# A change to a kernel

A Trainium2 kernel in raw Bass. Each change is traced through the code before it is run; then its result is given, and at the end why.

## The inputs

From the reference program:

~~~python
kernel_name = 'mk_dlrm_tower_d1_rec_r8_5f7763'
~~~

The reference program's inputs, by name, type and shape:

~~~text
r_dense: float32 [512, 128]
ids: int32 [512, 26]
tbl_0: float32 [125000, 128]
tbl_1: float32 [12500, 128]
tbl_2: float32 [1000, 128]
tbl_3: float32 [12500, 128]
tbl_4: float32 [1000, 128]
tbl_5: float32 [12500, 128]
tbl_6: float32 [12500, 128]
tbl_7: float32 [12500, 128]
tbl_8: float32 [1000, 128]
tbl_9: float32 [1000, 128]
tbl_10: float32 [12500, 128]
tbl_11: float32 [12500, 128]
tbl_12: float32 [12500, 128]
tbl_13: float32 [12500, 128]
tbl_14: float32 [1000, 128]
tbl_15: float32 [1000, 128]
tbl_16: float32 [1250, 128]
tbl_17: float32 [1250, 128]
tbl_18: float32 [1250, 128]
tbl_19: float32 [1000, 128]
tbl_20: float32 [1000, 128]
tbl_21: float32 [1250, 128]
tbl_22: float32 [1000, 128]
tbl_23: float32 [1000, 128]
tbl_24: float32 [1000, 128]
tbl_25: float32 [1000, 128]
W_top1: float32 [479, 512]
b_top1: float32 [512]
W_top2: float32 [512, 256]
b_top2: float32 [256]
W_top3: float32 [256, 1]
~~~

## The kernel

This version passes the check below.

~~~python
import concourse.bass as bass
from concourse import mybir
from contextlib import ExitStack
BATCH = 512
TABLES = 26
DIM = 128
VECTORS = TABLES + 1
HIDDEN1, HIDDEN2 = 512, 256
PAIRS = VECTORS * (VECTORS - 1) // 2
TILE = 128
TILES = BATCH // TILE
LAST = TILES - 1
QUADS = 4
QUAD = 32
GROUPS = TILE // QUADS
HALF = GROUPS // 2
SLABS = 3
FOLDED = SLABS * QUADS
K1 = SLABS + 1
CHUNKS1, CHUNKS2 = HIDDEN1 // 128, HIDDEN2 // 128
ROWS = [125000, 12500, 1000, 12500, 1000, 12500, 12500, 12500, 1000, 1000, 12500, 12500, 12500, 12500,
        1000, 1000, 1250, 1250, 1250, 1000, 1000, 1250, 1000, 1000, 1000, 1000]
LOOKUPS = 12
LOOK_GROUPS = [(0, 1), (2, 3), (4, 5), (6, 7), (8, 9), (10, 11)]
NGROUPS = len(LOOK_GROUPS)
LATE = list(LOOK_GROUPS[-1])
LOOKED_UP = [f for f in range(TABLES) if ROWS[f] == min(ROWS)][:LOOKUPS]
GATHERED = [f for f in range(TABLES) if f not in LOOKED_UP]
NG = len(GATHERED)
assert [i for g in LOOK_GROUPS for i in g] == list(range(LOOKUPS))
WARM_UP = 34
CHUNKS = 8
HALF_TABLE = CHUNKS // 2
PIECE = 2
TABLE_PARTS = min(ROWS) // CHUNKS
LOADED_PARTS = 128
PADDING = (LOADED_PARTS - TABLE_PARTS) * CHUNKS
ONEHOT_RING = 10
TABLE_RING = 3
ROW_TILES = 2
SET = 4
FIRST_TABLES = GATHERED + [LOOKED_UP[i] for i in LATE]
LOOK_COLUMN = [12, 13, 14, 1, 2, 3, 4, 5, 6, 7, 10, 11]
SET_COLUMN = [15, 19, 23, 8]
TWICE = [0, 12, 1, 2, 14]
GRAM_ROWS = list(range(VECTORS)) + TWICE
assert len(GRAM_ROWS) == QUAD
ORDER = [0] * VECTORS
for i, column in enumerate(LOOK_COLUMN):
    ORDER[column] = LOOKED_UP[i] + 1
for g, f in enumerate(GATHERED):
    ORDER[SET_COLUMN[g // SET] + g % SET] = f + 1
assert sorted(ORDER) == list(range(VECTORS))
CHOICES = [(VECTORS - FOLDED, FOLDED), (0, FOLDED), (FOLDED, VECTORS - 2 * FOLDED)]
LEFT_OUT = [(QUAD - 1, c) for c in range(QUADS - 1, FOLDED, QUADS)]
def assign_pairs():
    cells = {}
    for r, n in enumerate(GRAM_ROWS):
        for k, (first, width) in enumerate(CHOICES):
            for c in range(width):
                if first + c != n and (r, c) not in LEFT_OUT:
                    cells.setdefault((min(n, first + c), max(n, first + c)), []).append((r, c, k))
    taken = {}
    def give(pair, seen):
        for r, c, k in cells[pair]:
            if (r, c) not in seen:
                seen.add((r, c))
                if (r, c) not in taken or give(taken[r, c][0], seen):
                    taken[r, c] = (pair, k)
                    return True
        return False
    for pair in sorted(cells):
        assert give(pair, set())
    assert len(taken) == PAIRS
    return taken
def tile_tables(t):
    return FIRST_TABLES if t == 0 else GATHERED
def tile_set(t, k):
    n = len(tile_tables(t))
    return list(range(SET * k, min(SET * k + SET, n)))
NSETS = -(-NG // SET)
assert NSETS == -(-len(FIRST_TABLES) // SET)
W1_SPACING, W1_FROM, W2_FROM = 2, CHUNKS * 3 + 4, CHUNKS * 4 + 6
PLACES = 2
def tables_before(g):
    return sum(len(members) for members in LOOK_GROUPS[:g])
def high_pieces(g, c=CHUNKS):
    return -(-c // PIECE) if g == 0 else CHUNKS // PIECE + g
def low_pieces(g, c=CHUNKS):
    return CHUNKS // PIECE * g + -(-c // PIECE)
def place(i):
    return (i // 2) % 2, i % 2
def first_sample(g):
    return TILE if g == NGROUPS - 1 else 0
def turned_item(t, k):
    return 1 + t * NSETS + k
KEPT_TILE0 = tables_before(NGROUPS - 2) + 2
KEPT_TILE1 = KEPT_TILE0 + 4
KEPT_ALL = KEPT_TILE1 + 2
def slab_rows(s):
    return QUAD - 1 if s == QUADS - 1 else QUAD
def build(nc, dense, ids, lookup_ids, row_ids, tables, stacked, w1, w2, b2, w3, choose, y):
    fp32, fp32r, i32 = mybir.dt.float32, mybir.dt.float32r, mybir.dt.int32
    ALU = mybir.AluOpType
    ACT = mybir.ActivationFunctionType
    with ExitStack() as ctx:
        def sb(name, shape, dt=fp32):
            return ctx.enter_context(nc.sbuf_tensor(name, shape, dt))
        def ps(name, shape):
            return ctx.enter_context(nc.psum_tensor(name, shape, fp32))
        def sem(name):
            return ctx.enter_context(nc.semaphore(name))
        identity = sb("identity", [128, 128])
        ids_all = sb("ids_all", [TILE, len(LATE) + TILES * NG], i32)
        dense_rows = sb("dense_rows", [TILE, TILES, DIM])
        row_ids_sb = sb("row_ids_sb", [TABLE_PARTS, CHUNKS])
        table_sb = [sb(f"table_sb{i}", [LOADED_PARTS, 2, CHUNKS, DIM]) for i in range(TABLE_RING)]
        ids_sb = [sb(f"ids_sb{i}", [LOADED_PARTS, 2, BATCH], i32) for i in range(2)]
        high = [sb(f"high{i}", [TABLE_PARTS, 2, CHUNKS, DIM], fp32r) for i in range(2)]
        low = [sb(f"low{i}", [TABLE_PARTS, 2, CHUNKS, DIM], fp32r) for i in range(2)]
        onehot = sb("onehot", [TABLE_PARTS, ONEHOT_RING, 2, BATCH], fp32r)
        rows = sb("rows", [TILE, ROW_TILES, len(FIRST_TABLES), DIM])
        dense_t = sb("dense_t", [DIM, BATCH])
        vectors = sb("vectors", [DIM, BATCH, QUAD])
        pairs = [sb(f"pairs{i}", [128, SLABS, TILE]) for i in range(2)]
        choose_sb = sb("choose_sb", [128, 2 * FOLDED], i32)
        w1_sb = sb("w1_sb", [128, K1, HIDDEN1])
        w2_sb = sb("w2_sb", [128, CHUNKS1, HIDDEN2])
        b2_sb = sb("b2_sb", [128, CHUNKS2])
        w3_sb = sb("w3_sb", [128, CHUNKS2])
        assert FOLDED * GROUPS <= CHUNKS1 * DIM and TILE == DIM
        h1 = [table_sb[0][:, i, 0:CHUNKS1, :] for i in range(2)]
        h2 = table_sb[0][:, 0, CHUNKS1:CHUNKS1 + CHUNKS2, :]
        y_sb = table_sb[0][0:1, 1, CHUNKS1:2 * CHUNKS1, :].rearrange("p c d -> p (c d)")
        folded = [table_sb[1][:, i, 0:CHUNKS1, :].rearrange("p c d -> p (c d)")[:, 0:FOLDED * GROUPS]
                  .rearrange("p (c g) -> p c g", g=GROUPS) for i in range(2)]
        turned = [ps(f"turned{i}", [DIM, SET, TILE]) for i in range(2)]
        gram = ps("gram", [128, 2, HALF, 32])
        kept_ps = [ps(f"kept_ps{i}", [DIM, BATCH]) for i in range(4)]
        assert place(LOOKUPS - 1) == (1, 1)
        h1_ps = [kept_ps[0], kept_ps[1]]
        y_ps = kept_ps[2]
        h2_ps = kept_ps[3]
        layer1_last_ps = [turned[0][:, 0, :], turned[1][:, 0, :], h1_ps[1][:, 0:TILE], h1_ps[0][:, 0:TILE]]
        y_last_ps = gram[:, 1].rearrange("p g c -> p (g c)")[0:1, 0:TILE]
        layer2_last_ps = [gram[:, 0].rearrange("p g c -> p (g c)")[:, 0:TILE], h2_ps[:, 0:TILE]]
        s_ids = sem("s_ids")
        s_dense = sem("s_dense")
        s_mask = sem("s_mask")
        s_w1 = sem("s_w1")
        s_w2 = sem("s_w2")
        s_b2 = sem("s_b2")
        s_w3 = sem("s_w3")
        s_out = sem("s_out")
        s_gathered = [[sem(f"s_gathered{t}_{k}") for k in range(NSETS)] for t in range(TILES)]
        s_identity = sem("s_identity")
        s_pairs_init = sem("s_pairs_init")
        s_row_ids = sem("s_row_ids")
        s_first_tables = [sem(f"s_first_tables{h}") for h in range(2)]
        s_table = [sem(f"s_table{p}") for p in range(NGROUPS)]
        s_lookup_ids = [sem(f"s_lookup_ids{p}") for p in range(NGROUPS)]
        s_high = sem("s_high")
        s_low = sem("s_low")
        s_onehot = sem("s_onehot")
        s_onehot_read = sem("s_onehot_read")
        s_kept_act = sem("s_kept_act")
        s_turned = sem("s_turned")
        s_vec = sem("s_vec")
        s_gram = sem("s_gram")
        s_chosen = sem("s_chosen")
        s_folded = sem("s_folded")
        s_pairs_act = sem("s_pairs_act")
        s_pairs_dve = sem("s_pairs_dve")
        s_h1_ps = sem("s_h1_ps")
        s_h1 = sem("s_h1")
        s_h2_ps = sem("s_h2_ps")
        s_h2 = sem("s_h2")
        s_y_ps = sem("s_y_ps")
        s_y = sem("s_y")
        block = ctx.enter_context(nc.Block())
        def broadcast_ids(g):
            members = LOOK_GROUPS[g]
            a, n = members[0], len(members)
            slot, at = place(a)
            return ids_sb[slot][:, at:at + n, :], lookup_ids[a:a + n, :].partition_broadcast(LOADED_PARTS)
        def table_place(g):
            a, n = LOOK_GROUPS[g][0], len(LOOK_GROUPS[g])
            return table_sb[(a // 2) % TABLE_RING][0:TABLE_PARTS, a % 2:a % 2 + n]
        def high_place(g):
            a, n = LOOK_GROUPS[g][0], len(LOOK_GROUPS[g])
            return high[place(a)[0]][:, a % 2:a % 2 + n]
        def low_place(g):
            a, n = LOOK_GROUPS[g][0], len(LOOK_GROUPS[g])
            return low[place(a)[0]][:, a % 2:a % 2 + n]
        def bank(i):
            return kept_ps[2 * place(i)[0] + place(i)[1]]
        @block.sync
        def _(sp):
            def load_ids(g):
                if g >= PLACES:
                    sp.wait_ge(s_onehot, CHUNKS * (g - 1))
                to, source = broadcast_ids(g)
                sp.dma_start(to, source).then_inc(s_lookup_ids[g], 16)
            def load_tables(g):
                if g >= TABLE_RING:
                    sp.wait_ge(s_low, low_pieces(g - 3))
                for i in LOOK_GROUPS[g]:
                    r = i * min(ROWS)
                    sp.dma_start(table_sb[(i // 2) % TABLE_RING][:, i % 2],
                                 stacked[r:r + LOADED_PARTS * CHUNKS, :].rearrange("(p c) d -> p c d", c=CHUNKS))\
                      .then_inc(s_table[g], 16)
            def load_first_half_tables(h):
                a, b = h * HALF_TABLE, h * HALF_TABLE + HALF_TABLE
                for i in LOOK_GROUPS[0]:
                    r = i * min(ROWS)
                    sp.dma_start(table_sb[0][:, i, a:b],
                                 stacked[r:r + LOADED_PARTS * CHUNKS, :].rearrange("(p c) d -> p c d", c=CHUNKS)[:, a:b])\
                      .then_inc(s_first_tables[h], 16)
            sp.dma_start(ids_all[:], ids).then_inc(s_ids, 16)
            load_first_half_tables(0)
            load_first_half_tables(1)
            load_ids(1)
            load_tables(1)
            sp.dma_start(dense_rows[:], dense.rearrange("(j p) d -> p j d", p=TILE)).then_inc(s_dense, 16)
            for g in range(2, NGROUPS):
                load_tables(g)
                load_ids(g)
            sp.dma_start(choose_sb[:], choose).then_inc(s_mask, 16)
            for k in range(K1):
                sp.wait_ge(s_onehot_read, W1_FROM + W1_SPACING * k)
                sp.dma_start(w1_sb[:, k, :], w1[:, k, :]).then_inc(s_w1, 16)
            sp.wait_ge(s_onehot_read, W2_FROM)
            sp.dma_start(w2_sb[:], w2.rearrange("(k p) n -> p k n", p=128)).then_inc(s_w2, 16)
            sp.dma_start(b2_sb[:], b2).then_inc(s_b2, 16)
            sp.dma_start(w3_sb[:], w3).then_inc(s_w3, 16)
            sp.wait_ge(s_y, 2)
            sp.dma_start(y.rearrange("b o -> o b"), y_sb[:]).then_inc(s_out, 16)
            sp.wait_ge(s_out, 16)
        @block.gpsimd
        def _(pool):
            pool.memset(identity[:], 0.0).then_inc(s_identity, 1)
            pool.wait_ge(s_identity, 1)
            pool.affine_select(out=identity[:], in_=identity[:], compare_op=ALU.not_equal, fill=1.0, base=0,
                               pattern=[[-1, 128]], channel_multiplier=1).then_inc(s_identity, 1)
            pool.wait_ge(s_ids, 16)
            for t in range(TILES):
                first_id = 0 if t == 0 else len(LATE) + t * NG
                for k in range(NSETS):
                    if t >= ROW_TILES:
                        pool.wait_ge(s_turned, turned_item(t - ROW_TILES, k) + 1)
                    for g in tile_set(t, k):
                        pool.indirect_dma_start(rows[:, t % ROW_TILES, g, :], None, tables[tile_tables(t)[g]],
                                                bass.IndirectOffsetOnAxis(ids_all[:, first_id + g:first_id + g + 1], 0))\
                            .then_inc(s_gathered[t][k], 16)
        @block.tensor
        def _(pe):
            def turn_dense():
                pe.wait_ge(s_dense, 16)
                for j in range(TILES):
                    last = pe.transpose(turned[0][:, j, :], dense_rows[:, j, :], identity[:])
                last.then_inc(s_turned, 1)
            def turn(t, k):
                n = turned_item(t, k)
                pe.wait_ge(s_gathered[t][k], 16 * len(tile_set(t, k)))
                if n >= 2:
                    pe.wait_ge(s_vec, n - 1)
                for i, g in enumerate(tile_set(t, k)):
                    last = pe.transpose(turned[n % 2][:, i, :], rows[:, t % ROW_TILES, g, :], identity[:])
                last.then_inc(s_turned, 1)
            def look_ready(g):
                if g >= PLACES:
                    pe.wait_ge(s_kept_act, tables_before(g - 1))
                if g > 0:
                    pe.wait_ge(s_high, high_pieces(g))
            def look_high(g, c):
                n, first = CHUNKS * g + c, first_sample(g)
                if g == 0 and c % PIECE == 0:
                    pe.wait_ge(s_high, high_pieces(g, c + 1))
                pe.wait_ge(s_onehot, n + 1)
                for j, i in enumerate(LOOK_GROUPS[g]):
                    slot, at = place(i)
                    pe.matmul(bank(i)[:, first:], high[slot][:, at, c, :], onehot[:, n % ONEHOT_RING, j, first:],
                              start=(c == 0), stop=False)
            def look_low(g, c):
                n, first = CHUNKS * g + c, first_sample(g)
                pe.wait_ge(s_low, low_pieces(g, c + 1))
                for j, i in enumerate(LOOK_GROUPS[g]):
                    slot, at = place(i)
                    last = pe.matmul(bank(i)[:, first:], low[slot][:, at, c, :], onehot[:, n % ONEHOT_RING, j, first:],
                                     start=False, stop=(c == CHUNKS - 1))
                last.then_inc(s_onehot_read, 1)
            def look(g, a, b):
                if a == 0:
                    look_ready(g)
                for c in range(a, b):
                    look_high(g, c)
                    look_low(g, c)
            def gram_half(t, h):
                if h == 0:
                    pe.wait_ge(s_vec, turned_item(t, NSETS - 1) + 1)
                if t >= 1:
                    pe.wait_ge(s_folded, 2 * t + (h - 1))
                for g in range(HALF):
                    for q in range(QUADS):
                        v = vectors[:, t * TILE + q * GROUPS + h * HALF + g, :]
                        last = pe.matmul(gram[q * QUAD:q * QUAD + QUAD, h, g, 0:VECTORS], v, v[:, 0:VECTORS],
                                         start=True, stop=True)
                last.then_inc(s_gram, 1)
            def layer1_out(t, c):
                return layer1_last_ps[c] if t == LAST else h1_ps[t % 2][:, c * TILE:c * TILE + TILE]
            def layer1_dense(t):
                if t >= 2:
                    pe.wait_ge(s_h1, t - 1)
                for c in range(CHUNKS1):
                    pe.matmul(layer1_out(t, c), w1_sb[:, SLABS, c * 128:c * 128 + 128],
                              dense_t[:, t * TILE:t * TILE + TILE], start=(c == 0), stop=False)
            def layer1_dense_last(a, b):
                pe.wait_ge(s_h1, LAST if b == CHUNKS1 else LAST - 1)
                for c in range(a, b):
                    pe.matmul(layer1_out(LAST, c), w1_sb[:, SLABS, c * 128:c * 128 + 128],
                              dense_t[:, LAST * TILE:LAST * TILE + TILE], start=True, stop=False)
            def layer1_pairs(t, a, b):
                if a == 0:
                    pe.wait_ge(s_pairs_act, t + 1)
                    pe.wait_ge(s_pairs_dve, t + 1)
                for c in range(a, b):
                    for k in range(SLABS):
                        ends_bank = (c, k) == (CHUNKS1 - 1, SLABS - 1)
                        last = pe.matmul(layer1_out(t, c), w1_sb[:, k, c * 128:c * 128 + 128], pairs[t % 2][:, k, :],
                                         start=False, stop=ends_bank)
                if b == CHUNKS1:
                    last.then_inc(s_h1_ps, 1)
            def layer2(t, a, b):
                if a == 0:
                    pe.wait_ge(s_h1, t + 1)
                    if t >= 1:
                        pe.wait_ge(s_h2, t)
                for c in range(a, b):
                    for k in range(CHUNKS1):
                        last = pe.matmul(h2_ps[:, c * TILE:c * TILE + TILE], w2_sb[:, k, c * 128:c * 128 + 128],
                                         h1[t % 2][:, k, :], start=(k == 0), stop=(k == CHUNKS1 - 1))
                if b == CHUNKS2:
                    last.then_inc(s_h2_ps, 1)
            def layer3(t):
                pe.wait_ge(s_h2, t + 1)
                for k in range(CHUNKS2):
                    last = pe.matmul(y_ps[0:1, t * TILE:t * TILE + TILE], w3_sb[:, k:k + 1], h2[:, k, :],
                                     start=(k == 0), stop=(k == CHUNKS2 - 1))
                last.then_inc(s_y_ps, 1)
            def layers_last():
                t = LAST
                pe.wait_ge(s_pairs_act, t + 2)
                pe.wait_ge(s_pairs_dve, t + 2)
                for c in range(CHUNKS1):
                    for k in range(SLABS):
                        last = pe.matmul(layer1_out(t, c), w1_sb[:, k, c * 128:c * 128 + 128], pairs[t % 2][:, k, :],
                                         start=False, stop=(k == SLABS - 1))
                    last.then_inc(s_h1_ps, 1)
                    if c == 1:
                        layer3(t - 1)
                for c in range(CHUNKS2):
                    for k in range(CHUNKS1):
                        if c == 0:
                            pe.wait_ge(s_h1, t + (k + 1))
                        last = pe.matmul(layer2_last_ps[c], w2_sb[:, k, c * 128:c * 128 + 128], h1[t % 2][:, k, :],
                                         start=(k == 0), stop=(k == CHUNKS1 - 1))
                    last.then_inc(s_h2_ps, 1)
                for k in range(CHUNKS2):
                    pe.wait_ge(s_h2, t + (k + 1))
                    last = pe.matmul(y_last_ps, w3_sb[:, k:k + 1], h2[:, k, :], start=(k == 0), stop=(k == CHUNKS2 - 1))
                last.then_inc(s_y_ps, 1)
            pe.wait_ge(s_identity, 2)
            for j in range(WARM_UP):
                pe.transpose(turned[1][:, j % SET, :], identity[:], identity[:])
            look(0, 0, 8)
            turn_dense()
            look(1, 0, 4)
            turn(0, 0)
            look(1, 4, 8)
            turn(0, 1)
            look(2, 0, 4)
            turn(0, 2)
            look(2, 4, 8)
            turn(0, 3)
            look(3, 0, 8)
            turn(1, 0)
            look(4, 0, 4)
            turn(1, 1)
            look(4, 4, 8)
            turn(1, 2)
            g = NGROUPS - 1
            look(g, 0, 2)
            pe.wait_ge(s_kept_act, KEPT_TILE0)
            gram_half(0, 0)
            look(g, 2, 5)
            turn(1, 3)
            gram_half(0, 1)
            look(g, 5, 8)
            turn(2, 0)
            pe.wait_ge(s_w1, 16 * K1)
            pe.wait_ge(s_kept_act, KEPT_TILE1)
            layer1_dense(0)
            gram_half(1, 0)
            turn(2, 1)
            layer1_dense(1)
            layer1_pairs(0, 0, 2)
            gram_half(1, 1)
            layer1_pairs(0, 2, 4)
            turn(2, 2)
            turn(2, 3)
            pe.wait_ge(s_kept_act, KEPT_ALL)
            pe.wait_ge(s_w2, 16)
            pe.wait_ge(s_w3, 16)
            layer2(0, 0, 2)
            gram_half(2, 0)
            layer1_pairs(1, 0, 2)
            layer3(0)
            layer1_dense(2)
            gram_half(2, 1)
            layer1_pairs(1, 2, 4)
            turn(3, 0)
            layer2(1, 0, 2)
            turn(3, 1)
            layer3(1)
            layer1_pairs(2, 0, 2)
            turn(3, 2)
            turn(3, 3)
            gram_half(LAST, 0)
            layer1_pairs(2, 2, 4)
            layer1_dense_last(0, 3)
            gram_half(LAST, 1)
            layer1_dense_last(3, 4)
            layer2(2, 0, 2)
            layers_last()
        def set_columns(t, k):
            a, n = SET_COLUMN[k], len(tile_set(t, k))
            return vectors[:, t * TILE:t * TILE + TILE, a:a + n].rearrange("p b v -> p v b")
        def move(copy, t, s, q, a, b):
            return copy(pairs[t % 2][s * QUAD:s * QUAD + slab_rows(s), :, q * GROUPS + a:q * GROUPS + b],
                        folded[t % 2][q * QUAD:q * QUAD + slab_rows(s), s:FOLDED:QUADS, a:b])
        ACT_MOVES = [(s, q) for s in range(QUADS) for q in (0, 1)]
        DVE_MOVES = [(s, q) for s in range(QUADS) for q in (2, 3)]
        @block.scalar
        def _(act):
            to, source = broadcast_ids(0)
            act.dma_start(to, source).then_inc(s_lookup_ids[0], 16)
            act.dma_start(row_ids_sb[:], row_ids).then_inc(s_row_ids, 16)
            act.wait_ge(s_identity, 2)
            act.activation(dense_t[0:1, 0:1], identity[0:1, 0:1], ACT.Abs)
            def split_high(g):
                act.wait_ge(s_table[g], 16 * len(LOOK_GROUPS[g]))
                if g >= PLACES:
                    act.wait_ge(s_onehot_read, CHUNKS * (g - 1))
                act.copy(high_place(g), table_place(g)).then_inc(s_high, 1)
            def split_high_first():
                for c in range(0, CHUNKS, PIECE):
                    act.wait_ge(s_first_tables[c // HALF_TABLE], 16 * len(LOOK_GROUPS[0]))
                    act.copy(high_place(0)[:, :, c:c + PIECE], table_place(0)[:, :, c:c + PIECE]).then_inc(s_high, 1)
            def take_kept(g, a=0, b=BATCH):
                act.wait_ge(s_onehot_read, CHUNKS * (g + 1))
                for i in LOOK_GROUPS[g]:
                    column = LOOK_COLUMN[i]
                    if column in TWICE:
                        act.copy(vectors[:, a:b, VECTORS + TWICE.index(column)], bank(i)[:, a:b])
                    act.copy(vectors[:, a:b, column], bank(i)[:, a:b]).then_inc(s_kept_act, 1)
            def take_dense():
                act.wait_ge(s_turned, 1)
                act.copy(dense_t[:], turned[0][:].rearrange("p j b -> p (j b)"))
                act.copy(vectors[:, :, VECTORS + TWICE.index(0)], turned[0][:].rearrange("p j b -> p (j b)"))
                act.copy(vectors[:, :, 0], turned[0][:].rearrange("p j b -> p (j b)")).then_inc(s_vec, 1)
            def take_set(t, k):
                n = turned_item(t, k)
                act.wait_ge(s_turned, n + 1)
                act.copy(set_columns(t, k), turned[n % 2][:, 0:len(tile_set(t, k)), :]).then_inc(s_vec, 1)
            def move_pairs(t):
                if t >= 2:
                    act.wait_ge(s_h1_ps, t - 1)
                act.wait_ge(s_folded, 2 * t + 2)
                for s, q in ACT_MOVES:
                    last = move(act.copy, t, s, q, 0, GROUPS)
                last.then_inc(s_pairs_act, 1)
            def move_half(t, h):
                if t >= 2:
                    act.wait_ge(s_h1_ps, t - 1)
                act.wait_ge(s_folded, 2 * t + (h + 1))
                for s, q in ACT_MOVES:
                    last = move(act.copy, t, s, q, h * HALF, h * HALF + HALF)
                last.then_inc(s_pairs_act, 1)
            def relu1(t):
                act.wait_ge(s_h1_ps, t + 1)
                if t >= 2:
                    act.wait_ge(s_h2_ps, t - 1)
                act.activation(h1[t % 2][:].rearrange("p c b -> p (c b)"), h1_ps[t % 2][:], ACT.Relu).then_inc(s_h1, 1)
            def relu2(t):
                act.wait_ge(s_h2_ps, t + 1)
                if t >= 1:
                    act.wait_ge(s_y_ps, t)
                for c in range(CHUNKS2):
                    last = act.activation(h2[:, c, :], h2_ps[:, c * TILE:c * TILE + TILE], ACT.Relu,
                                          bias=b2_sb[:, c:c + 1])
                last.then_inc(s_h2, 1)
            split_high_first()
            split_high(1)
            take_kept(0)
            take_dense()
            split_high(2)
            take_set(0, 0)
            take_kept(1)
            take_set(0, 1)
            split_high(3)
            take_set(0, 2)
            take_kept(2)
            take_set(0, 3)
            split_high(4)
            take_kept(3)
            split_high(5)
            take_set(1, 0)
            take_set(1, 1)
            take_kept(4, 0, TILE)
            take_kept(4, TILE, BATCH)
            take_set(1, 2)
            take_set(1, 3)
            act.wait_ge(s_pairs_init, 1)
            take_kept(5, TILE, 2 * TILE)
            move_pairs(0)
            take_set(2, 0)
            take_set(2, 1)
            take_kept(5, 2 * TILE, BATCH)
            relu1(0)
            take_set(2, 2)
            take_set(2, 3)
            move_pairs(1)
            act.wait_ge(s_b2, 16)
            relu2(0)
            move_pairs(2)
            relu1(1)
            relu2(1)
            move_half(3, 0)
            relu1(2)
            move_half(3, 1)
            relu2(2)
            act.wait_ge(s_h2_ps, LAST - 1)
            for c in range(CHUNKS1):
                act.wait_ge(s_h1_ps, LAST + c + 1)
                act.activation(h1[LAST % 2][:, c, :], layer1_last_ps[c], ACT.Relu).then_inc(s_h1, 1)
            act.wait_ge(s_y_ps, LAST)
            for c in range(CHUNKS2):
                act.wait_ge(s_h2_ps, LAST + c + 1)
                act.activation(h2[:, c, :], layer2_last_ps[c], ACT.Relu, bias=b2_sb[:, c:c + 1]).then_inc(s_h2, 1)
        @block.vector
        def _(dve):
            def one_hot(g, c):
                a, n = LOOK_GROUPS[g][0], len(LOOK_GROUPS[g])
                slot, at = place(a)
                if c == 0:
                    dve.wait_ge(s_lookup_ids[g], 16)
                chunk = CHUNKS * g + c
                if chunk >= ONEHOT_RING:
                    dve.wait_ge(s_onehot_read, chunk - ONEHOT_RING + 1)
                first = first_sample(g)
                dve.tensor_scalar(onehot[:, chunk % ONEHOT_RING, 0:n, first:], ids_sb[slot][0:TABLE_PARTS, at:at + n, first:],
                                  row_ids_sb[:, c:c + 1], None, ALU.is_equal).then_inc(s_onehot, 1)
            def split_low(g, c):
                e = c + PIECE
                if g == 0 or c == 0:
                    dve.wait_ge(s_high, high_pieces(g, e))
                dve.tensor_tensor(low_place(g)[:, :, c:e], table_place(g)[:, :, c:e],
                                  high_place(g)[:, :, c:e].bitcast(fp32), ALU.subtract).then_inc(s_low, 1)
            def fold(t, h):
                dve.wait_ge(s_gram, 2 * t + (h + 1))
                if t >= 2:
                    dve.wait_ge(s_pairs_act, t - 1)
                half = folded[t % 2][:, :, h * HALF:h * HALF + HALF]
                columns = gram[:, h].rearrange("p g c -> p c g")
                (a, n), (b, m), (c, k) = CHOICES
                dve.tensor_copy(half[:, 0:n], columns[:, a:a + n]).then_inc(s_chosen, 1)
                dve.wait_ge(s_chosen, 2 * (2 * t + h) + 1)
                dve.copy_predicated(half[:, 0:m], choose_sb[:, 0:m].unsqueeze(2).to_broadcast([128, m, HALF]),
                                    columns[:, b:b + m]).then_inc(s_chosen, 1)
                dve.wait_ge(s_chosen, 2 * (2 * t + h) + 2)
                dve.copy_predicated(half[:, 0:k], choose_sb[:, FOLDED:FOLDED + k].unsqueeze(2).to_broadcast([128, k, HALF]),
                                    columns[:, c:c + k]).then_inc(s_folded, 1)
            def move_pairs(t):
                if t >= 2:
                    dve.wait_ge(s_h1_ps, t - 1)
                dve.wait_ge(s_folded, 2 * t + 2)
                for s, q in DVE_MOVES:
                    last = move(dve.tensor_copy, t, s, q, 0, GROUPS)
                last.then_inc(s_pairs_dve, 1)
            def take_set(t, k):
                n = turned_item(t, k)
                dve.wait_ge(s_vec, n)
                dve.wait_ge(s_turned, n + 1)
                dve.tensor_copy(set_columns(t, k), turned[n % 2][:, 0:len(tile_set(t, k)), :]).then_inc(s_vec, 1)
            def move_half(t, h):
                dve.wait_ge(s_folded, 2 * t + (h + 1))
                dve.wait_ge(s_h1_ps, t - 1)
                for s, q in DVE_MOVES:
                    last = move(dve.tensor_copy, t, s, q, h * HALF, h * HALF + HALF)
                last.then_inc(s_pairs_dve, 1)
            dve.memset(pairs[0][:], 1.0)
            dve.memset(pairs[1][:], 1.0).then_inc(s_pairs_init, 1)
            dve.wait_ge(s_row_ids, 16)
            for g in range(NGROUPS):
                if g >= PLACES:
                    dve.wait_ge(s_onehot_read, CHUNKS * (g - 1))
                for c in range(CHUNKS):
                    one_hot(g, c)
                    if (c + 1) % PIECE == 0:
                        split_low(g, c + 1 - PIECE)
            dve.wait_ge(s_pairs_init, 1)
            dve.wait_ge(s_mask, 16)
            for t in range(LAST):
                fold(t, 0)
                fold(t, 1)
                move_pairs(t)
            for k in range(NSETS):
                take_set(LAST, k)
            for h in range(2):
                fold(LAST, h)
                move_half(LAST, h)
            dve.wait_ge(s_y_ps, LAST)
            dve.tensor_copy(y_sb[:, 0:LAST * TILE], y_ps[0:1, 0:LAST * TILE]).then_inc(s_y, 1)
            dve.wait_ge(s_y_ps, TILES)
            dve.tensor_copy(y_sb[:, LAST * TILE:], y_last_ps).then_inc(s_y, 1)
def kernel(**inputs):
    import numpy as np
    import concourse.bacc as bacc
    from concourse.bass_utils import run_bass_kernel_spmd
    w_top1 = np.asarray(inputs["W_top1"])
    w1 = np.zeros((128, K1, HIDDEN1), w_top1.dtype)
    choose = np.zeros((128, 2 * FOLDED), np.int32)
    taken = assign_pairs()
    for r, n in enumerate(GRAM_ROWS):
        for c in range(FOLDED):
            if (r, c) in taken:
                pair, k = taken[r, c]
                a, b = sorted(ORDER[m] for m in pair)
                w1[c % QUADS * QUAD + r, c // QUADS] = w_top1[a * VECTORS - a * (a + 1) // 2 + b - a - 1]
            else:
                k = 0 if CHOICES[0][0] + c != n else 1
            if k > 0:
                choose[r::QUAD, (k - 1) * FOLDED + c] = 1
    r, c = LEFT_OUT[0]
    w1[c % QUADS * QUAD + r, c // QUADS] = np.asarray(inputs["b_top1"])
    w1[:, SLABS] = w_top1[PAIRS:]
    arrays = {
        "dense": np.asarray(inputs["r_dense"]),
        "ids": np.concatenate([np.asarray(inputs["ids"])[:TILE, GATHERED + [LOOKED_UP[i] for i in LATE]],
                               np.asarray(inputs["ids"])[TILE:, GATHERED].reshape(LAST, TILE, NG).transpose(1, 0, 2)
                               .reshape(TILE, LAST * NG)], 1),
        "lookup_ids": np.ascontiguousarray(np.asarray(inputs["ids"])[:, LOOKED_UP].T),
        "row_ids": np.arange(TABLE_PARTS * CHUNKS, dtype=np.float32).reshape(TABLE_PARTS, CHUNKS),
        "w1": w1,
        "w2": np.asarray(inputs["W_top2"]),
        "b2": np.ascontiguousarray(np.asarray(inputs["b_top2"]).reshape(CHUNKS2, 128).T),
        "w3": np.ascontiguousarray(np.asarray(inputs["W_top3"]).reshape(CHUNKS2, 128).T),
        "choose": choose,
    }
    arrays["stacked"] = np.concatenate([np.asarray(inputs[f"tbl_{f}"]) for f in LOOKED_UP]
                                       + [np.zeros((PADDING, DIM), np.float32)])
    for f in range(TABLES):
        arrays[f"table{f}"] = np.asarray(inputs[f"tbl_{f}"])
    nc = bacc.Bacc("TRN2", target_bir_lowering=False, num_devices=1)
    ins = {n: nc.dram_tensor(n, a.shape, mybir.dt.from_np(a.dtype), kind="ExternalInput").ap()
           for n, a in arrays.items()}
    y = nc.dram_tensor("y", (BATCH, 1), mybir.dt.float32, kind="ExternalOutput").ap()
    build(nc, ins["dense"], ins["ids"], ins["lookup_ids"], ins["row_ids"],
          [ins[f"table{f}"] for f in range(TABLES)],
          ins["stacked"], ins["w1"], ins["w2"], ins["b2"], ins["w3"], ins["choose"], y)
    return run_bass_kernel_spmd(nc, [arrays], core_ids=[0]).results[0]["y"]
~~~

## The check

Each version is built for the chip and then run in the instruction-level simulator with its race detector on. The run must end, and the outputs must be finite and agree with the reference within bounds. A version can fail by a data race, a semaphore race, a deadlock, NaN or inf, wrong values, a read of memory that it has not written, or a refusal by the build. The simulator fills memory that was never written with NaN and refuses most reads of bytes that still belong to an earlier tile. The race detector takes semaphore waits and drains, with what follows from them, as order. Queue order serves between TensorE's matmuls and transposes, except in the row-tile case below; on another engine it does not order a compute instruction's write after an earlier compute instruction's read, whatever the distance. It also counts as data races, when nothing orders them, two engines on one PSUM bank and 32-partition quadrant, reads included; two matmuls from different row tiles of one tiling mode into one bank and quadrant; and two Pool instructions in which different Q7 cores both read or both write the same 16 partitions, the cores being counted from each operand's start partition. A wait on an engine's compute instruction covers its earlier compute instructions. Most reads of SBUF or PSUM bytes last written under another tensor's name are refused, padding included.

## Change 1, to the kernel above

~~~diff
--- before.py
+++ after.py
@@ -171,6 +171,7 @@
         s_folded = sem("s_folded")
         s_pairs_act = sem("s_pairs_act")
         s_pairs_dve = sem("s_pairs_dve")
+        s_pairs_pool = sem("s_pairs_pool")
         s_h1_ps = sem("s_h1_ps")
         s_h1 = sem("s_h1")
         s_h2_ps = sem("s_h2_ps")
@@ -351,6 +352,7 @@
                 t = LAST
                 pe.wait_ge(s_pairs_act, t + 2)
                 pe.wait_ge(s_pairs_dve, t + 2)
+                pe.wait_ge(s_pairs_pool, 2)
                 for c in range(CHUNKS1):
                     for k in range(SLABS):
                         last = pe.matmul(layer1_out(t, c), w1_sb[:, k, c * 128:c * 128 + 128], pairs[t % 2][:, k, :],
@@ -440,6 +442,17 @@
                         folded[t % 2][q * QUAD:q * QUAD + slab_rows(s), s:FOLDED:QUADS, a:b])
         ACT_MOVES = [(s, q) for s in range(QUADS) for q in (0, 1)]
         DVE_MOVES = [(s, q) for s in range(QUADS) for q in (2, 3)]
+        POOL_LAST = [(2, 1), (3, 1), (2, 3), (3, 3)]
+        ACT_LAST = [m for m in ACT_MOVES if m not in POOL_LAST]
+        DVE_LAST = [m for m in DVE_MOVES if m not in POOL_LAST]
+        @block.gpsimd
+        def _(pool):
+            for h in range(2):
+                pool.wait_ge(s_h1_ps, LAST - 1)
+                pool.wait_ge(s_folded, 2 * LAST + (h + 1))
+                for s, q in POOL_LAST:
+                    last = move(pool.tensor_copy, LAST, s, q, h * HALF, h * HALF + HALF)
+                last.then_inc(s_pairs_pool, 1)
         @block.scalar
         def _(act):
             to, source = broadcast_ids(0)
@@ -483,7 +496,7 @@
                 if t >= 2:
                     act.wait_ge(s_h1_ps, t - 1)
                 act.wait_ge(s_folded, 2 * t + (h + 1))
-                for s, q in ACT_MOVES:
+                for s, q in ACT_LAST:
                     last = move(act.copy, t, s, q, h * HALF, h * HALF + HALF)
                 last.then_inc(s_pairs_act, 1)
             def relu1(t):
@@ -532,9 +545,10 @@
             move_pairs(1)
             act.wait_ge(s_b2, 16)
             relu2(0)
+            relu1(1)
             move_pairs(2)
-            relu1(1)
             relu2(1)
+            take_set(3, 2)
             move_half(3, 0)
             relu1(2)
             move_half(3, 1)
@@ -589,13 +603,14 @@
                 last.then_inc(s_pairs_dve, 1)
             def take_set(t, k):
                 n = turned_item(t, k)
-                dve.wait_ge(s_vec, n)
+                if k < 2:
+                    dve.wait_ge(s_vec, n)
                 dve.wait_ge(s_turned, n + 1)
                 dve.tensor_copy(set_columns(t, k), turned[n % 2][:, 0:len(tile_set(t, k)), :]).then_inc(s_vec, 1)
             def move_half(t, h):
                 dve.wait_ge(s_folded, 2 * t + (h + 1))
                 dve.wait_ge(s_h1_ps, t - 1)
-                for s, q in DVE_MOVES:
+                for s, q in DVE_LAST:
                     last = move(dve.tensor_copy, t, s, q, h * HALF, h * HALF + HALF)
                 last.then_inc(s_pairs_dve, 1)
             dve.memset(pairs[0][:], 1.0)
@@ -614,7 +629,7 @@
                 fold(t, 0)
                 fold(t, 1)
                 move_pairs(t)
-            for k in range(NSETS):
+            for k in (0, 1, 3):
                 take_set(LAST, k)
             for h in range(2):
                 fold(LAST, h)
~~~

### Trace

1. The diff, hunk by hunk.
   - New semaphore `s_pairs_pool`.
   - `layers_last` adds `pe.wait_ge(s_pairs_pool, 2)`.
   - A second `@block.gpsimd` body copies four (s, q) blocks of `folded[1]` into `pairs[1]` per half of tile 3; `ACT_LAST` and `DVE_LAST` drop those blocks.
   - ACT `move_half` uses `ACT_LAST`.
   - The ACT sequence puts `relu1(1)` before `move_pairs(2)` and adds `take_set(3, 2)` before `move_half(3, 0)`; it touches `turned[1]`, `vectors`, `s_vec`, `s_turned`.
   - DVE `take_set` waits on `s_vec` only for `k < 2`; DVE `move_half` uses `DVE_LAST`.
   - The DVE loop for the last tile takes sets 0, 1, 3.

2. Coverage of the moves. `ACT_MOVES` is s = 0..3 with q = 0, 1; `DVE_MOVES` the same s with q = 2, 3. `POOL_LAST` holds (2,1), (3,1), (2,3), (3,3). ACT keeps 6, DVE keeps 6, Pool has 4: all 16 blocks, each once. Pool writes partitions 64..95 or 96..126 at columns 32..63 and 96..127, halves of 16. No block is shared, so no overlapping writes.

3. Are the Pool operands legal? Both `pairs[1]` and `folded[1]` (a view of `table_sb[1]`) are fp32 SBUF; the Trainium skill's PSUM page bars Pool only from PSUM. Starts are multiples of 32, with 32 or 31 partitions. Input start 32 and output start 64 differ, but counted from each start, core 0 takes the first 16 and core 1 the next 16. Instructions (2,1) and (3,1) both read 32..., with the same cores; (2,1) and (2,3) both write 64..., with the same cores. No different-core overlap among these moves.

4. Order of the Pool reads and writes. `pool.wait_ge(s_folded, 2 * LAST + (h + 1))` gives 7, then 8. `fold(3, h)` issues the seventh and eighth increments after its final `copy_predicated`, and earlier steps on that half are chained by `s_chosen`. The write into `pairs[1]` follows the reads by `layer1_pairs(1, ...)`: its `last.then_inc(s_h1_ps, 1)` is the second, and Pool waits for `LAST - 1` = 2. The `memset` of `pairs[1]` and tile 1's moves precede that by the PE waits. The reader has `pe.wait_ge(s_pairs_pool, 2)`, the total of two increments, both from Pool. These close.

5. Does the second Pool body stall anything? It stands after the gathers in the text. Tile 3's last gather needs `s_turned` at `turned_item(1, 3) + 1` = 9, reached long before. How `Block` joins two bodies of one engine is not printed; taken as concatenation, there is no cycle.

6. ACT reorder. `relu1(1)` waits `s_h1_ps >= 2`. PE reaches `layer1_pairs(1, 2, 4)` after `layer2(0)`, `gram_half(2, 0)`, `layer3(0)`, `layer1_dense(2)` and `gram_half(2, 1)`. Those need `s_h2 >= 1` (`relu2(0)`, earlier on ACT), `s_h1 >= 1` (`relu1(0)`), `s_pairs_act >= 2` (`move_pairs(1)`, earlier) and `s_folded` up to 4 from DVE. DVE's `fold(2, 0)` needs `s_pairs_act >= 1`. Nothing there needs `move_pairs(2)`. `layer1_pairs(2, 0, 2)`, which needs it, comes later on PE. No cycle.

7. ACT `take_set(3, 2)`: `NSETS` is ceil(14/4) = 4, so n = `turned_item(3, 2)` = 1 + 12 + 2 = 15, and ACT waits `s_turned >= 16`. PE gets there through `layer3(1)` (`s_h2 >= 2`, `relu2(1)`, earlier on ACT) and `layer1_pairs(2, 0, 2)` (`s_pairs_act >= 3`, `move_pairs(2)`, earlier). It closes as to deadlock. It reads `turned[1]` and writes `vectors` columns 19..22; DVE's item 16 reads `turned[0]` and writes 8 and 9. Separate banks and columns.

8. Now `s_vec`, with items of tile 3 as 13, 14, 15, 16. ACT takes items 0..12 and brings it to 13. DVE takes 13 after `dve.wait_ge(s_vec, 13)`, making 14, and takes 14 after `s_vec >= 14` and `s_turned >= 15`. ACT takes 15 after only `act.wait_ge(s_turned, n + 1)`, which is 16. DVE takes 16 after `s_turned >= 17`.

9. The PE waits, from `if n >= 2: pe.wait_ge(s_vec, n - 1)`:
   - `turn(3, 0)`, n = 13: 12.
   - `turn(3, 1)`, n = 14: 13.
   - `turn(3, 2)`, n = 15: 14, so items 0..13 are taken. Could item 14 or 15 have served in place of 13? Item 14 is taken by DVE after 13; item 15 is not turned yet. Exact.
   - `turn(3, 3)`, n = 16: 15, meant to say items 0..14 are taken, since `turned[0]` held item 14.

10. Can the wait for 15 be met otherwise? After item 13 the count is 14. `turn(3, 2)` completes and raises `s_turned` to 16, releasing ACT. Item 14's copy on DVE and item 15's copy on ACT are then each free to increment. Whichever is first brings 14 to 15. If ACT is first, PE passes with item 14 still being read.

11. Is there a hidden order of DVE's item 14 before ACT's item 15? ACT's preceding work, `relu2(1)`, rests on `layer2(1, 0, 2)`, which PE issues before `turn(3, 1)`. PE between `turn(3, 1)` and `turn(3, 2)` waits on `s_h2 >= 2`, `s_pairs_act >= 3`, `s_pairs_dve >= 3`, `s_gathered[3][2]`, and then `s_vec >= 14`. The DVE increment to `s_pairs_dve` comes from `move_pairs(2)`, ahead of every `take_set(LAST, k)`. None covers item 14. In the old code, DVE alone made increments 14..17, so 15 meant item 14. That order is now gone.

12. The consequence: `turn(3, 3)` writes `turned[0]` while DVE's `tensor_copy` of item 14 may still read it, with nothing ordering them. It is a data hazard too, on one PSUM bank, but its root is the wait at 15, which two engines' unordered increments can satisfy.

13. Remaining `s_vec` wait: `gram_half(3, 0)` wants 17, the total of all increments, so items 15 and 16 in either order are both covered. `layer1_dense_last` writes `turned[0]` and `turned[1]` after that. The later folds on DVE are unaffected; `relu1(2)` and the last layers have the producers counted above.

14. Weighing: Pool moves, the ACT reorder and the totals close. The wait `s_vec >= 15` in `turn(3, 3)` can be met by DVE's item 14 or by ACT's item 15, on every schedule structurally unordered. That ambiguous wait comes ahead of the transpose whose write it fails to protect, so the semaphore race is forecast as the first report, with a data race on `turned[0]` as the second candidate.

Verdict before the run: it fails with a semaphore race (chance of passing: 5 in 100).

### Result

The version failed with a semaphore race.

~~~text
SemaphoreRace: Activation (I-1516) increments semaphore 147:s_vec from 15 to 16 and is not ordered after PE (I-1187)'s wait for it >= 15, which can be met by DVE (I-1761) (incremented it to 15) and also by this update: on hardware the wait may pass after either.
~~~

## Trying a fix

Step 10 found it: PE's wait for 15 in `turn(3, 3)` should count DVE's item 14 (I-1761), yet Activation's item 15 (I-1516) can meet it. Activation must increment after item 14; waiting for `s_vec` at `turned_item(LAST, 2)` = 15 supplies that.

~~~diff
--- before.py
+++ after.py
@@ -549,4 +549,5 @@
             move_pairs(2)
             relu2(1)
+            act.wait_ge(s_vec, turned_item(LAST, 2))
             take_set(3, 2)
             move_half(3, 0)
~~~

Activation's increment now follows all 15 that PE counted. DVE's item 16 needs `s_turned` at 17, so it follows PE's wait. `gram_half(3, 0)` still counts all 17. Item 14 needs nothing later on Activation, so no cycle forms, and `turned[0]` is read before it is overwritten. A second fault hidden in the Pool moves remains the main risk; their counts and partitions appear sound. Chance of passing: 90 in 100.

The patched version passed the check.

The pass confirms that the added `s_vec` wait closes the reported race, and the check found no second fault; the patched version was not run on a chip. It cures the fault and keeps every part of the change. It gives up the overlap of item 15's copy on ACT with item 14's on DVE. "Activation must increment after item 14" is too strong: an increment ordered after PE's wait would also be safe.

## Why change 1 failed

The settled rule for an at-least wait decides: an increment it did not count is safe when ordered after the wait or after the increments it counted. Activation's increment for item 15 rested on `s_turned` at 16, which `turn(3, 2)` raises before PE's wait for 15, so it was ordered after neither that wait nor DVE's increment for item 14.

A chip could be harmed: the Trainium skill's PSUM page says a TensorE write concurrent with a VectorE read in one bank and quadrant raises an error and mostly returns wrong data. That timing was not run.

The trace in hindsight. The forecast was right, with the right cause; steps 8 to 11 decided it. Step 7 is false at "`vectors` columns 19..22": `SET_COLUMN[2]` is 23, so item 15 fills 23 to 26, while 19 to 22 belong to item 14. The columns remain disjoint from 8 and 9. Step 12's hazard on `turned[0]` is absent from the patched version, where a count of 15 again covers item 14. Step 5 rested on concatenation of the two Pool bodies, which is not printed; the patched version keeps both bodies and passes, so two bodies of one engine are accepted, though the pass does not print how they are joined.

To carry over. When one of several consecutive producers of a counted semaphore moves to another engine, check each wait for at least a count: an increment that it does not count is safe when ordered after the wait or after the increments that it counts.
